# A change to a kernel

A Trainium2 kernel in Tile for eight cores. Each change is traced through the code before it is run; then its result is given, and at the end why.

## The inputs

From the reference program:

~~~python
kernel_name = 'mk_adaln_d1_jaxref_r8_75536b'
~~~

The reference program's inputs, by name, type and shape, before any split over the cores:

~~~text
L0_attn_hidden_states: bfloat16 [8, 256, 256]
L0_attn_wq: bfloat16 [256, 2048]
L0_attn_wk: bfloat16 [256, 512]
L0_attn_wv: bfloat16 [256, 512]
L0_attn_wo: bfloat16 [2048, 256]
L0_attn_query_scale: bfloat16 [128]
L0_attn_key_scale: bfloat16 [128]
L0_ffn_Wg: bfloat16 [8, 256, 256]
L0_ffn_Wu: bfloat16 [8, 256, 256]
L0_ffn_Wd: bfloat16 [8, 256, 256]
L0_ffn_Ga: bfloat16 [2, 256, 64]
L0_ffn_Gb: bfloat16 [2, 64, 256]
L0_ffn_Ua: bfloat16 [2, 256, 64]
L0_ffn_Ub: bfloat16 [2, 64, 256]
L0_ffn_Da: bfloat16 [2, 256, 64]
L0_ffn_Db: bfloat16 [2, 64, 256]
L0_ffn_Wr: bfloat16 [256, 8]
L0_ffn_temperature: bfloat16 [1]
L0_c: bfloat16 [8, 256]
L0_wmod: bfloat16 [256, 1536]
~~~

## The kernel

This version passes the check below.

~~~python
import math
import ml_dtypes
import numpy as np
import concourse.bass as bass
from concourse import mybir
from concourse.libnrt import PhysicalAddress, get_dma_mask_from_physical, logical_to_physical_core_id
BF = mybir.dt.bfloat16
FH = mybir.dt.float16
F32 = mybir.dt.float32
U32 = mybir.dt.uint32
A = mybir.AluOpType
AF = mybir.ActivationFunctionType
AX = mybir.AxisListType
ORDER = """
bn1 silu0 bn0 expw ba1 ba0 csh rsa csl csb_ mp.a rsb mr.a m1.a idb x32_ xh1 xh0 pT1 qkg_ pT0 hT1 hT0 A.k xl_ A.q01 raw.k cnt_ pwv_ sq.k m2.k A.q00
wvT_ raw.q01 red.k px_ sqa.q01 m1.q01 pow.k A.q11 m1.k m2.q01 ad.q01 raw.q11 M.0 pow.q01 eps.k rn.k sqa.q11 m1.q11 m2.q11 ad.q11 eps.q01 rn.q01 hb1
raw.q00 pow.q11 ad.k rp.ga sq.q00 m1.q00 A.q10 qn.k eps.q11 re.ga rn.q11 Me.0 rs.ga Av raw.q10 rt.ga ru.ga red.q00 M.1 sqa.q10 qn.q11 m2.q10 m1.q10
pow.q00 C.k ad.q10 Me.1 ev C.q11 m2.q00 T.k pow.q10 eps.q00 rn.q00 ad.q00 T.q11 pw.1 hb2 eps.q10 w16.1 S.12 rn.q10 wrf_ S.13 th.12 qn.q10 U.1 ex.12
mp.b pw.0 mr.b base.1 th.13 pm.12 C.q10 m1.b U.0 w16.0 T.q10 ex.13 mk.12 S.11 qn.q01 pv1.12 pm.13 th.11 S.10 rc1.12 dv1.12 pv0.12 ex.11 mk.13 rc0.12
C.q01 dv0.12 qn.q00 th.10 T.q01 pa.12 pm.11 S.03 ex.10 pv0.13 mk.11 aT.12 S.02 pm.10 base.0 th.03 pv0.11 rc0.13 dv0.13 wo.12 rc0.11 ex.03 pv1.11
dv0.11 mk.10 rc1.11 C.q00 dv1.11 th.02 pm.03 pv0.10 ex.02 T.q00 mk.03 rc0.10 pa.11 dv0.10 S.00 aT.11 pm.02 pv1.10 th.00 wo.11 mk.02 rc1.10 dv1.10
pv0.03 ex.00 pa.10 rc0.03 dv0.03 S.01 aT.10 pm.00 pv1.03 th.01 wo.10 rc1.03 mk.00 dv1.03 pv1.02 ex.01 pa.03 rc1.02 dv1.02 aT.03 pm.01 pv0.00 silu_warm
pv1.00 rc0.00 mk.01 dv0.00 wo.03 rc1.00 pv1.13 dv1.00 rc1.13 pv0.02 dv1.13 rc0.02 pv1.01 dv0.02 rc1.01 pa.02 dv1.01 aT.02 pa.13 wo.02 aT.13 pa.00
pv0.01 aT.00 wo.13 rc0.01 dv0.01 wo.00 x1a.1 pa.01 x1b.1 rp.gb aT.01 bn.1 re.gb wo.01 ba.1 rs.1 rs.gb x1a.0 xn.1 x1b.0 tp.1 bn.0 ba.0 h2f.1 rs.0 rt.gb
pl.1 h2.1 ru.gb tl.1 gu2.1 u.1 xn.0 inh.1 ua.1 ub.1 z1.1 rup.1 fb.1 tp.0 f2.1 mx.1 si2.1 ix.1 ixf.1 la.1 ma.1 mb.1 gu1.1 h2f.0 l1.1 mu2.1 h2.0 mc.1
la.0 fs.1 z2.1 si1.1 fz.1 gu0.1 w0.1 ws.1 l1.0 no.1 fd.1 fm.1 w1.1 mu1.1 pl.0 fr.1 gu0.0 tl.0 wt.1 u.0 inh.0 si0.1 z1.0 z2.0 ua.0 ub.0 mu0.1 rup.0
pb0.1 si0.0 fb.0 gu1.0 mx.0 fs.0 ix.0 wb0.1 f2.0 mu0.0 pb1.1 we0.1 si1.0 gu2.0 we1.1 wb1.1 ixf.0 mb.0 fz.0 w0.0 we2.1 dn0.1 si2.0 ws.0 no.0 ld.1 fd.0
fm.0 dn2.1 fr.0 dl.1 ma.0 mc.0 db.1 w1.0 dn1.1 wt.0 mu1.0 pb1.0 pb0.0 mu2.0 wb1.0 gu3.1 wb0.0 we2.0 we0.0 gu3.0 si3.1 we1.0 mu3.1 ld.0 si3.0 dn0.0
we3.1 dl.0 mu3.0 dn3.1 dn1.0 we3.0 y1.1 dn2.0 y2.1 db.0 dn3.0 send.1 y1.0 y2.0 send.0
"""
def input_shard_spec():
    return {
        "L0_attn_hidden_states": (("core_a", "core_b", "hbm"), None, None),
        "L0_c": (("core_a", "core_b", "hbm"), None),
    }
def _tables():
    S, D, W = 256, 128, 128
    half = D // 2
    inv = 1.0 / 10000.0 ** (np.arange(half, dtype=np.float32) / half)
    ang = np.outer(np.arange(S, dtype=np.float32), inv)
    cos = np.concatenate([np.cos(ang), np.cos(ang)], -1)
    sin = np.concatenate([np.sin(ang), -np.sin(ang)], -1)
    tok = lambda t: t.reshape(2, 128, D).transpose(1, 0, 2).reshape(128, 2 * D)
    pos = np.arange(S)
    win = (np.abs(pos[:, None] - pos[None, :]) <= W).astype(np.float32)
    cnt = win.sum(-1)
    winp = win.reshape(2, 128, S).transpose(1, 0, 2).reshape(128, 2 * S)
    h = np.concatenate([tok(cos), tok(sin), np.eye(128, dtype=np.float32), winp], 1).astype(np.float16)
    f = np.concatenate(
        [
            np.broadcast_to(1.0 / cnt, (128, S)),
            (1.0 / cnt).reshape(2, 128).T,
            cnt.reshape(2, 128).T,
            np.broadcast_to(np.arange(8), (128, 8)),
            np.eye(128),
        ],
        1,
    ).astype(np.float32)
    return h, f
def kernel(tc, ins, outs):
    nc = tc.nc
    v, s, g_, pe, sp = nc.vector, nc.scalar, nc.gpsimd, nc.tensor, nc.sync
    out = outs[0]
    tab_h, tab_f = _tables()
    d_h = nc.inline_tensor(tab_h, name="tab_h")
    d_f = nc.inline_tensor(tab_f, name="tab_f")
    i = {k[3:]: a for k, a in ins.items()}
    import contextlib
    es = contextlib.ExitStack()
    with es:
        wp = es.enter_context(tc.sbuf_pool(name="w", bufs=1))
        cp = es.enter_context(tc.sbuf_pool(name="c", bufs=1))
        rp = es.enter_context(tc.sbuf_pool(name="r", bufs=2))
        ps = es.enter_context(tc.psum_pool(name="ps", bufs=1))
        def big(name):
            return ps.tile([128, 1024], F32, name=name, tag="big", bufs=2)
        def mid(name, dt=F32):
            return ps.tile([128, 512 if dt == F32 else 1024], dt, name=name, tag="mid", bufs=2)
        warm = wp.tile([128, 1], F32, name="warm")
        v.memset(warm[:], 0.0)
        c_sb = wp.tile([128, 2], BF, name="c_sb")
        wk = wp.tile([128, 2, 512], BF, name="wk")
        tf = wp.tile([128, 396], F32, name="tf")
        qks = wp.tile([128, 2], BF, name="qks")
        x_sb = wp.tile([128, 2, 256], BF, name="x_sb")
        wmod_v = i["wmod"].rearrange("(p k) n -> p k n", k=2)
        wmod = wp.tile([128, 2, 1536], BF, name="wmod")
        th = wp.tile([128, 1152], FH, name="th")
        with tc.manual_schedule():
            s.dma_start(out=c_sb[:], in_=i["c"][0].rearrange("(p k) -> p k", k=2))
            s.dma_start(out=wk[:], in_=i["attn_wk"].rearrange("(k p) n -> p k n", p=128))
            s.activation(warm[:], warm[:], AF.Silu)
            sp.dma_start(out=x_sb[:], in_=i["attn_hidden_states"][0].rearrange("(t p) e -> p t e", p=128))
            sp.dma_start(out=wmod[:, :, 0:512], in_=wmod_v[:, :, 0:512])
            sp.dma_start(out=th[:, 0:640], in_=d_h[:, 0:640])
            sp.dma_start(out=qks[:, 0:1], in_=i["attn_query_scale"].rearrange("(p o) -> p o", o=1))
            sp.dma_start(out=qks[:, 1:2], in_=i["attn_key_scale"].rearrange("(p o) -> p o", o=1))
        wq = wp.tile([128, 2, 2048], BF, name="wq")
        wq_v = i["attn_wq"].rearrange("(k p) n -> p k n", p=128)
        wv = wp.tile([128, 2, 512], BF, name="wv")
        sp.dma_start(out=wq[:, :, 0:1024], in_=wq_v[:, :, 0:1024])
        sp.dma_start(out=wv[:], in_=i["attn_wv"].rearrange("(k p) n -> p k n", p=128))
        sp.dma_start(out=th[:, 640:1152], in_=d_h[:, 640:1152])
        sp.dma_start(out=tf[:], in_=d_f[:, :])
        sp.dma_start(out=wq[:, :, 1024:2048], in_=wq_v[:, :, 1024:2048])
        wo = wp.tile([128, 16, 256], BF, name="wo")
        sp.dma_start(out=wo[:], in_=i["attn_wo"].rearrange("(h p) n -> p h n", p=128))
        sp.dma_start(out=wmod[:, :, 512:1536], in_=wmod_v[:, :, 512:1536])
        wr = wp.tile([128, 2, 8], BF, name="wr")
        sp.dma_start(out=wr[:], in_=i["ffn_Wr"].rearrange("(k p) e -> p k e", p=128))
        temp = wp.tile([128, 1], BF, name="temp")
        sp.dma_start(out=temp[:], in_=i["ffn_temperature"].rearrange("(o p) -> o p", o=1).to_broadcast([128, 1]))
        wg = wp.tile([128, 8, 2, 256], BF, name="wg")
        wu = wp.tile([128, 8, 2, 256], BF, name="wu")
        wd = wp.tile([128, 8, 2, 256], BF, name="wd")
        gu_a = wp.tile([128, 2, 2, 128], BF, name="gu_a")
        gu_b = wp.tile([128, 2, 256], BF, name="gu_b")
        d_a = wp.tile([128, 2, 2, 64], BF, name="d_a")
        d_b = wp.tile([128, 256], BF, name="d_b")
        ev = lambda n: i[n].rearrange("e (k p) f -> p e k f", p=128)
        for lo, hi in ((0, 4), (4, 8)):
            for w_t, nm in ((wg, "ffn_Wg"), (wu, "ffn_Wu"), (wd, "ffn_Wd")):
                sp.dma_start(out=w_t[:, lo:hi], in_=ev(nm)[:, lo:hi])
        for e in range(2):
            sp.dma_start(out=gu_a[:, e, :, 0:64], in_=ev("ffn_Ga")[:, e])
            sp.dma_start(out=gu_a[:, e, :, 64:128], in_=ev("ffn_Ua")[:, e])
        sp.dma_start(out=gu_b[0:64], in_=i["ffn_Gb"].rearrange("e r f -> r e f"))
        sp.dma_start(out=gu_b[64:128], in_=i["ffn_Ub"].rearrange("e r f -> r e f"))
        for e in range(2):
            sp.dma_start(out=d_a[:, e], in_=ev("ffn_Da")[:, e])
        sp.dma_start(out=d_b[:], in_=i["ffn_Db"].rearrange("e r d -> (e r) d"))
        cos_t = th[:, 0:256].rearrange("p (t d) -> p t d", t=2)
        sin_t = th[:, 256:512].rearrange("p (t d) -> p t d", t=2)
        idh = th[:, 512:640]
        win = th[:, 640:1152].rearrange("p (k q) -> p k q", k=2)
        r0_row = tf[:, 0:256]
        r0_col = tf[:, 256:258]
        cnt_col = tf[:, 258:260]
        iota8 = tf[:, 260:268]
        idf = tf[:, 268:396]
        idb = wp.tile([128, 128], BF, name="idb")
        half_c = wp.tile([128, 8], F32, name="half_c")
        v.memset(half_c[:], 0.5)
        nhalf_c = wp.tile([128, 2], F32, name="nhalf_c")
        v.memset(nhalf_c[:], -0.5)
        u_bias = wp.tile([128, 1], F32, name="u_bias")
        v.memset(u_bias[:], (0.5 - 1.0 / math.e) / 0.6)
        T = {}
        def task(f):
            T[f.__name__] = f
            return f
        def reg(name, f):
            T[name] = f
        cs = cp.tile([128, 2], F32, name="cs")
        cs_hl = cp.tile([128, 2, 2], BF, name="cs_hl")
        reg("silu0", lambda: s.activation(cs[:], c_sb[:], AF.Silu))
        reg("expw", lambda: s.activation(warm[:], warm[:], AF.Exp))
        reg("csh", lambda: v.tensor_copy(cs_hl[:, :, 0], cs[:]))
        reg("csl", lambda: v.tensor_tensor(cs_hl[:, :, 1], cs[:], cs_hl[:, :, 0], op=A.subtract))
        reg("idb", lambda: v.tensor_copy(idb[:], idh))
        def mod_cols(cols, name):
            n = len(cols)
            pm = mid("pm_" + name)
            for j, c0 in enumerate(cols):
                for k in range(2):
                    pe.matmul(pm[:, 2 * j : 2 * j + 2], wmod[:, k, c0 : c0 + 128], cs_hl[:, k, :], start=(k == 0), stop=(k == 1), skip_group_check=True)
            return pm
        def mod_cols2(pm, m):
            n = m.shape[1]
            v.tensor_reduce(m[:], pm[:, 0 : 2 * n].rearrange("p (n h) -> p n h", h=2), axis=AX.X, op=A.add)
        mA = cp.tile([128, 4], F32, name="mA")
        mB = cp.tile([128, 4], F32, name="mB")
        pm_ = {}
        def mod_tasks(n, m, cols):
            def p():
                pm_[n] = mod_cols(cols, n)
            reg("mp." + n, p)
            reg("mr." + n, lambda: mod_cols2(pm_[n], m))
            reg("m1." + n, lambda: v.tensor_scalar(m[:, 2:4], m[:, 2:4], 1.0, None, op0=A.add))
        mod_tasks("a", mA, [0, 128, 256, 384])
        mod_tasks("b", mB, [768, 896, 1024, 1152])
        mv1 = cp.tile([128, 2, 2], F32, name="mv1")
        st1 = cp.tile([128, 2, 6], F32, name="st1")
        rs1 = cp.tile([128, 2], F32, name="rs1")
        xh = cp.tile([128, 2, 256], FH, name="xh")
        hT = cp.tile([128, 2, 256], FH, name="hT")
        pT_ = {}
        for t in range(2):
            reg("bn%d" % t, lambda t=t: v.bn_stats(st1[:, t], x_sb[:, t]))
            reg("ba%d" % t, lambda t=t: v.bn_aggr(mv1[:, t], st1[:, t]))
            reg("xh%d" % t, lambda t=t: v.tensor_scalar(xh[:, t], x_sb[:, t], mv1[:, t, 0:1], rs1[:, t : t + 1], op0=A.subtract, op1=A.mult))
        reg("rsa", lambda: g_.tensor_scalar(rs1[:], mv1[:, :, 1], 1e-5, None, op0=A.add))
        reg("rsb", lambda: g_.tensor_tensor(rs1[:], rs1[:], nhalf_c[:, 0:2], op=A.pow))
        def pT(k):
            pT_[k] = mid("pTx", FH)
            for t in range(2):
                pe.transpose(pT_[k][:, t * 128 : t * 128 + 128], xh[:, t, k * 128 : k * 128 + 128], idh)
        reg("pT0", lambda: pT(0))
        reg("pT1", lambda: pT(1))
        reg("hT0", lambda: s.activation(hT[:, 0], pT_[0][:, 0:256], AF.Identity, bias=mA[:, 0:1], scale=mA[:, 2:3]))
        reg("hT1", lambda: v.tensor_scalar(hT[:, 1], pT_[1][:, 0:256], mA[:, 3:4], mA[:, 1:2], op0=A.mult, op1=A.add))
        x32 = cp.tile([128, 2, 256], F32, name="x32")
        xl = cp.tile([128, 2, 256], FH, name="xl")
        @task
        def x32_():
            for t in range(2):
                g_.tensor_scalar(x32[:, t], x_sb[:, t], mv1[:, t, 0:1], rs1[:, t : t + 1], op0=A.subtract, op1=A.mult)
        @task
        def xl_():
            g_.tensor_tensor(xl[:], x32[:], xh[:], op=A.subtract)
        qk_g = cp.tile([128, 1], F32, name="qk_g")
        cs_b = cp.tile([128, 4, 128], BF, name="cs_b")
        @task
        def qkg_():
            v.tensor_tensor(qk_g[:], qks[:, 0:1], qks[:, 1:2], op=A.mult)
        @task
        def csb_():
            v.tensor_copy(cs_b[:], cs_hl[:].rearrange("p k h -> p (k h)")[:, :, None].to_broadcast([128, 4, 128]))
        b_, raw_, sq_, m1_, m2_, ss_, nr_, rn_, qn_, pq_, T_ = ({} for _ in range(11))
        def chunk(c):
            cos8 = cos_t[:, :, None, :].to_broadcast([128, 2, 4, 128]) if c == "k" else cos_t[:, int(c[1])][:, None, :].to_broadcast([128, 8, 128])
            sin8 = sin_t[:, :, None, :].to_broadcast([128, 2, 4, 128]) if c == "k" else sin_t[:, int(c[1])][:, None, :].to_broadcast([128, 8, 128])
            shp = (lambda a: a[:].rearrange("p (t h) d -> p t h d", t=2)) if c == "k" else (lambda a: a[:])
            def A_():
                b = big("b_" + c)
                for n in range(2):
                    t = n if c == "k" else int(c[1])
                    w_ap = wk if c == "k" else wq[:, :, (2 * int(c[2]) + n) * 512 : (2 * int(c[2]) + n) * 512 + 512]
                    for k in range(2):
                        pe.matmul(b[:, n * 512 : n * 512 + 512], hT[:, k, t * 128 : t * 128 + 128], w_ap[:, k], start=(k == 0), stop=(k == 1))
                b_[c] = b
            def raw():
                raw_[c] = rp.tile([128, 8, 128], FH, name="raw", bufs=3)
                s.activation(raw_[c][:].rearrange("p h d -> p (h d)"), b_[c][:], AF.Copy)
            def sq():
                sq_[c] = rp.tile([128, 8, 128], F32, name="sq", bufs=3)
                s.activation(sq_[c][:], raw_[c][:], AF.Square)
            def sqa():
                j_ = rp.tile([128, 8, 128], BF, name="sqj", bufs=2)
                ss_[c] = rp.tile([128, 8], F32, name="ss", bufs=3)
                for h in range(8):
                    s.activation(j_[:, h], raw_[c][:, h], AF.Square, accum_out=ss_[c][:, h : h + 1])
            def m1():
                m1_[c] = rp.tile([128, 8, 128], FH, name="m1", bufs=3)
                v.tensor_tensor(shp(m1_[c]), shp(raw_[c]), cos8, op=A.mult)
            def m2():
                m2_[c] = rp.tile([128, 8, 128], FH, name="m2", bufs=3)
                v.tensor_tensor(shp(m2_[c]), shp(raw_[c]), sin8, op=A.mult)
            def ad():
                f1, f2 = m1_[c], m2_[c]
                v.tensor_tensor(f1[:, :, 0:64], f1[:, :, 0:64], f2[:, :, 64:128], op=A.add)
                v.tensor_tensor(f1[:, :, 64:128], f1[:, :, 64:128], f2[:, :, 0:64], op=A.add)
            def red():
                ss_[c] = rp.tile([128, 8], F32, name="ss", bufs=3)
                v.tensor_reduce(ss_[c][:], sq_[c][:], axis=AX.X, op=A.add)
            def pow_():
                nr_[c] = rp.tile([128, 8], F32, name="nr", bufs=3)
                g_.tensor_tensor(nr_[c][:], ss_[c][:], half_c[:], op=A.pow)
            def eps():
                v.tensor_scalar(nr_[c][:], nr_[c][:], 1e-6, None, op0=A.add)
            def rn():
                rn_[c] = rp.tile([128, 8], F32, name="rn", bufs=3)
                v.reciprocal(rn_[c][:], nr_[c][:])
            def qn():
                qn_[c] = rp.tile([128, 8, 128], FH, name="qn", bufs=3)
                g_.tensor_tensor(qn_[c][:], m1_[c][:], rn_[c][:][:, :, None].to_broadcast([128, 8, 128]), op=A.mult)
            def qnv():
                qn_[c] = rp.tile([128, 8, 128], FH, name="qn", bufs=3)
                for h in range(8):
                    v.tensor_scalar(qn_[c][:, h], m1_[c][:, h], rn_[c][:, h : h + 1], None, op0=A.mult)
            def C_():
                pq_[c] = mid("pq_" + c, FH)
                for h in range(8):
                    pe.transpose(pq_[c][:, h * 128 : h * 128 + 128], qn_[c][:, h, :], idh)
            def T__():
                T_[c] = cp.tile([128, 8, 128], FH, name="T_" + c)
                of = T_[c][:].rearrange("p h q -> p (h q)")
                if c == "k":
                    s.activation(of, pq_[c][:], AF.Copy, scale=qk_g[:])
                else:
                    v.tensor_copy(of, pq_[c][:])
            def Ta():
                T_[c] = cp.tile([128, 8, 128], FH, name="T_" + c)
                s.activation(T_[c][:].rearrange("p h q -> p (h q)"), pq_[c][:], AF.Copy)
            for nm, f in (("A", A_), ("raw", raw), ("sq", sq), ("sqa", sqa), ("m1", m1), ("m2", m2), ("ad", ad), ("red", red), ("pow", pow_), ("eps", eps), ("rn", rn), ("qn", qn), ("qnv", qnv), ("C", C_), ("T", T__), ("Ta", Ta)):
                reg(nm + "." + c, f)
        for c in ("k", "q00", "q01", "q10", "q11"):
            chunk(c)
        v1 = cp.tile([128, 2, 4, 130], FH, name="v1")
        w16 = cp.tile([128, 2, 4, 130], FH, name="w16")
        base = cp.tile([128, 2, 4, 128], F32, name="base")
        pw_ = {}
        @task
        def cnt_():
            g_.memset(v1[:, :, :, 128:129], 1.0)
            for t in range(2):
                g_.tensor_copy(w16[:, t, :, 128:129], cnt_col[:, t : t + 1][:, :, None].to_broadcast([128, 4, 1]))
        @task
        def Av():
            b = big("b_v")
            for t in range(2):
                for k in range(2):
                    pe.matmul(b[:, t * 512 : t * 512 + 512], hT[:, k, t * 128 : t * 128 + 128], wv[:, k], start=(k == 0), stop=(k == 1))
            b_["v"] = b
        @task
        def ev():
            s.activation(v1[:, :, :, 0:128], b_["v"][:].rearrange("p (t h d) -> p t h d", t=2, h=4), AF.Copy)
        def win_sum(t):
            def pw():
                pw_[t] = mid("pw%d" % t)
                for k in range(2):
                    pe.matmul(pw_[t][:], win[:, k, t * 128 : t * 128 + 128], v1[:, k, :, 0:128], start=(k == 0), stop=(k == 1))
            def w16f():
                s.activation(w16[:, t, :, 0:128], pw_[t][:].rearrange("p (h d) -> p h d", h=4), AF.Copy)
            def basef():
                g_.tensor_scalar(base[:, t], w16[:, t, :, 0:128], r0_col[:, t : t + 1], None, op0=A.mult)
            reg("pw.%d" % t, pw)
            reg("w16.%d" % t, w16f)
            reg("base.%d" % t, basef)
        win_sum(0)
        win_sum(1)
        hb = cp.tile([128, 2, 256], F32, name="hb")
        wvT = cp.tile([128, 4, 256], BF, name="wvT")
        M32 = cp.tile([128, 2, 256], F32, name="M32")
        pu_ = {}
        @task
        def px_():
            px = pu_["px"] = mid("px")
            for e in range(2):
                n = 0
                for src in (xh, xl):
                    for k in range(2):
                        pe.matmul(px[:, e * 256 : e * 256 + 256], src[:, k, e * 128 : e * 128 + 128], win[:, k, :], start=(n == 0), stop=(n == 3))
                        n += 1
        @task
        def hb1():
            v.tensor_tensor(hb[:], pu_["px"][:].rearrange("p (e q) -> p e q", e=2), r0_row[:, None, :].to_broadcast([128, 2, 256]), op=A.mult)
        @task
        def hb2():
            for e in range(2):
                g_.tensor_scalar(hb[:, e], hb[:, e], mA[:, 2 + e : 3 + e], mA[:, e : e + 1], op0=A.mult, op1=A.add)
        @task
        def pwv_():
            p = pu_["pwv"] = mid("pwv", BF)
            for k in range(2):
                for h in range(4):
                    pe.transpose(p[:, h * 256 + k * 128 : h * 256 + k * 128 + 128], wv[:, k, h * 128 : h * 128 + 128], idb[:])
        @task
        def wvT_():
            v.tensor_copy(wvT[:].rearrange("p h e -> p (h e)"), pu_["pwv"][:])
        def m_half(e):
            def M():
                pu_[e] = mid("pM")
                for h in range(16):
                    pe.matmul(pu_[e][:, 0:256], wvT[:, h // 4, e * 128 : e * 128 + 128], wo[:, h, :], start=(h == 0), stop=(h == 15))
            def Me():
                s.activation(M32[:, e], pu_[e][:, 0:256], AF.Copy)
            reg("M.%d" % e, M)
            reg("Me.%d" % e, Me)
        m_half(0)
        m_half(1)
        row = {}
        def mod_row(c0, name):
            def p():
                pm = pu_[name] = mid("pr_" + name)
                for k in range(2):
                    for h in range(2):
                        pe.matmul(pm[:, 0:256], cs_b[:, 2 * k + h, :], wmod[:, k, c0 : c0 + 256], start=(k == 0 and h == 0), stop=(k == 1 and h == 1))
            r = row[name] = cp.tile([128, 256], F32, name="row_" + name)
            sg = cp.tile([128, 256], F32, name="sg_" + name)
            ab = cp.tile([128, 256], F32, name="ab_" + name)
            reg("rp." + name, p)
            reg("re." + name, lambda: s.activation(ab[:], pu_[name][:, 0:256], AF.Abs))
            reg("rs." + name, lambda: v.tensor_scalar(sg[:], pu_[name][:, 0:256], 0.0, 2.0, op0=A.is_ge, op1=A.mult))
            reg("rt." + name, lambda: v.tensor_scalar(sg[:], sg[:], -1.0, None, op0=A.add))
            reg("ru." + name, lambda: v.scalar_tensor_tensor(r[:], ab[:], 0.25, sg[:], op0=A.max, op1=A.mult))
        mod_row(512, "ga")
        mod_row(1280, "gb")
        rt = cp.tile([128, 1], F32, name="rt")
        wrf = cp.tile([128, 2, 8], F32, name="wrf")
        @task
        def wrf_():
            v.reciprocal(rt[:], temp[:])
            v.tensor_scalar(wrf[:], wr[:], rt[:], None, op0=A.mult)
        acc_, S_, t_, e_, p_, pv_, rsm_, dev_, pa_, aT_ = ({} for _ in range(10))
        def tok_tile(t):
            def U():
                acc_[t] = ps.tile([128, 512], F32, name="acc%d" % t, tag="acc", bufs=2)
                for e in range(2):
                    pe.matmul(acc_[t][:, 0:256], hb[:, e, t * 128 : t * 128 + 128], M32[:, e, :], start=(e == 0), stop=False, skip_group_check=True)
            reg("U.%d" % t, U)
        def unit(t, g):
            u = "%d%d" % (t, g)
            nq = "q%d%d" % (t, g // 2)
            def S():
                S_[u] = big("S")
                for k in range(2):
                    pe.matmul(S_[u][:, k * 512 : k * 512 + 512], T_["k"][:, k * 4 + g, :], T_[nq][:, (g % 2) * 4 : (g % 2) * 4 + 4, :], start=True, stop=True)
            def th_():
                t_[u] = rp.tile([128, 1024], F32, name="t32", bufs=2)
                s.activation(t_[u][:], S_[u][:], AF.Tanh, scale=1.0 / (50.0 * math.sqrt(128.0)))
            def ex():
                e_[u] = rp.tile([128, 1024], F32, name="e32", bufs=2)
                s.activation(e_[u][:], t_[u][:], AF.Exp, scale=50.0)
            def pm():
                p_[u] = rp.tile([128, 2, 4, 128], FH, name="p16", bufs=3)
                v.tensor_scalar(p_[u][:].rearrange("p k h q -> p (k h q)"), e_[u][:], -1.0, None, op0=A.add)
            def mk():
                k = 1 - t
                a = p_[u][:, k]
                g_.affine_select(a, a, pattern=[[0, 4], [-1 if t else 1, 128]], compare_op=A.is_ge, fill=0.0, base=0, channel_multiplier=1 if t else -1)
            def pv(x):
                p = pv_[u, x] = mid("pv")
                pvv = p[:, 0:258].rearrange("p (h d) -> p h d", h=2)
                pe.matmul(pvv, idh, w16[:, t, g, 0:129][:, None, :].to_broadcast([128, 2, 129]), start=True, stop=False, skip_group_check=True)
                for k in (t, 1 - t):
                    for h in range(2):
                        pe.matmul(pvv[:, h, :], p_[u][:, k, 2 * x + h, :], v1[:, k, g, 0:129], start=False, stop=(k == 1 - t), skip_group_check=True)
            def rc(x):
                rsm_[u, x] = rp.tile([128, 2], F32, name="rsm", bufs=4)
                v.reciprocal(rsm_[u, x][:], pv_[u, x][:, 0:258].rearrange("p (h d) -> p h d", h=2)[:, :, 128])
            def dv(x):
                if u not in dev_:
                    dev_[u] = rp.tile([128, 4, 128], FH, name="dev", bufs=3)
                pvv = pv_[u, x][:, 0:258].rearrange("p (h d) -> p h d", h=2)
                for h in range(2):
                    v.scalar_tensor_tensor(dev_[u][:, 2 * x + h, :], pvv[:, h, 0:128], rsm_[u, x][:, h : h + 1], base[:, t, g, :], op0=A.mult, op1=A.subtract)
            def pa():
                pa_[u] = mid("pa", FH)
                for h in range(4):
                    pe.transpose(pa_[u][:, h * 128 : h * 128 + 128], dev_[u][:, h, :], idh)
            def aT():
                aT_[u] = rp.tile([128, 4, 128], FH, name="aT", bufs=3)
                s.activation(aT_[u][:].rearrange("p h q -> p (h q)"), pa_[u][:, 0:512], AF.Copy)
            def aTv():
                aT_[u] = rp.tile([128, 4, 128], FH, name="aT", bufs=3)
                v.tensor_copy(aT_[u][:].rearrange("p h q -> p (h q)"), pa_[u][:, 0:512])
            def wo_():
                for h in range(4):
                    pe.matmul(acc_[t][:, 0:256], aT_[u][:, h, :], wo[:, g * 4 + h, :], start=False, stop=(g == 3 and h == 3), skip_group_check=True)
            for nm, f in (("S", S), ("th", th_), ("ex", ex), ("pm", pm), ("mk", mk), ("pa", pa), ("aT", aT), ("aTv", aTv), ("wo", wo_)):
                reg(nm + "." + u, f)
            for x in range(2):
                reg("pv%d.%s" % (x, u), lambda x=x: pv(x))
                reg("rc%d.%s" % (x, u), lambda x=x: rc(x))
                reg("dv%d.%s" % (x, u), lambda x=x: dv(x))
        for t in range(2):
            tok_tile(t)
            for g in range(4):
                unit(t, g)
        LOW, CEN = 0.5 - math.log(4.0 / 3.0), 1.0 / math.e
        def tail(t):
            sm = lambda n, w=8, dt=F32: cp.tile([128, w], dt, name="%s_%d" % (n, t))
            x1 = sm("x1", 256)
            st, mv, rs = sm("st", 6), sm("mv", 2), sm("rs", 1)
            xn = sm("xn", 256)
            h2 = cp.tile([128, 2, 128], BF, name="h2_%d" % t)
            h2f = cp.tile([128, 2, 128], F32, name="h2f_%d" % t)
            D = {}
            R = lambda n, f: reg("%s.%d" % (n, t), f)
            cols = lambda k: (mB[:, k : k + 1], mB[:, 2 + k : 3 + k])
            R("x1a", lambda: v.tensor_tensor(x1[:], acc_[t][:, 0:256], row["ga"][:], op=A.mult))
            R("x1b", lambda: v.tensor_tensor(x1[:], x1[:], x_sb[:, t], op=A.add))
            R("bn", lambda: v.bn_stats(st[:], x1[:]))
            R("ba", lambda: v.bn_aggr(mv[:], st[:]))
            def rs_():
                g_.tensor_scalar(rs[:], mv[:, 1:2], 1e-5, None, op0=A.add)
                g_.tensor_tensor(rs[:], rs[:], nhalf_c[:, 0:1], op=A.pow)
            R("rs", rs_)
            R("xn", lambda: v.tensor_scalar(xn[:], x1[:], mv[:, 0:1], rs[:], op0=A.subtract, op1=A.mult))
            def tp():
                D["p"] = mid("pT2")
                for k in range(2):
                    pe.transpose(D["p"][:, k * 128 : k * 128 + 128], xn[:, k * 128 : k * 128 + 128], idf)
            R("tp", tp)
            def h2f_():
                for k in range(2):
                    b, sc = cols(k)
                    v.tensor_scalar(h2f[:, k], D["p"][:, k * 128 : k * 128 + 128], sc, b, op0=A.mult, op1=A.add)
            R("h2f", h2f_)
            R("h2", lambda: s.activation(h2[:], h2f[:], AF.Copy))
            def pl():
                D["l"] = mid("pl")
                for k in range(2):
                    pe.matmul(D["l"][:, 0:8], h2f[:, k], wrf[:, k, :], start=(k == 0), stop=(k == 1))
            R("pl", pl)
            tl, u, inh, z, ua, rup, fb, mx, fz, f2, w0, ixf, ma, mb = (sm(n) for n in ("tl", "u", "inh", "z", "ua", "rup", "fb", "mx", "fz", "f2", "w0", "ixf", "ma", "mb"))
            ix = sm("ix", 8, U32)
            ws, no, fs = sm("ws", 1), sm("no", 1), sm("fs", 1)
            wtb = sm("wtb", 8, BF)
            R("tl", lambda: s.activation(tl[:], D["l"][:, 0:8], AF.Tanh, scale=0.5))
            R("u", lambda: s.activation(u[:], tl[:], AF.Tanh, scale=0.5 / 0.6, bias=u_bias[:]))
            R("inh", lambda: v.tensor_scalar(inh[:], tl[:], 0.5, 0.5, op0=A.mult, op1=A.add))
            R("z1", lambda: v.tensor_scalar(z[:], inh[:], LOW, None, op0=A.is_ge))
            R("z2", lambda: v.scalar_tensor_tensor(z[:], inh[:], 0.5, z[:], op0=A.is_le, op1=A.mult))
            R("ua", lambda: v.scalar_tensor_tensor(ua[:], u[:], -1.0, u[:], op0=A.mult, op1=A.max))
            R("ub", lambda: v.tensor_scalar(ua[:], ua[:], 1.0, None, op0=A.add))
            R("rup", lambda: v.reciprocal(rup[:], ua[:]))
            R("fb", lambda: v.tensor_scalar(fb[:], rup[:], 2.0, -1.0, op0=A.mult, op1=A.add))
            R("mx", lambda: v.max(mx[:], fb[:]))
            R("fz", lambda: v.tensor_tensor(fz[:], fb[:], z[:], op=A.mult))
            R("f2", lambda: v.tensor_tensor(f2[:], fb[:], fb[:], op=A.mult))
            R("ix", lambda: v.max_index(ix[:], mx[:], fb[:]))
            R("w0", lambda: v.tensor_tensor(w0[:], f2[:], fz[:], op=A.mult))
            R("ixf", lambda: v.tensor_copy(ixf[:, 0:2], ix[:, 0:2]))
            R("ws", lambda: v.tensor_reduce(ws[:], w0[:], axis=AX.X, op=A.add))
            R("ma", lambda: v.scalar_tensor_tensor(ma[:], iota8, ixf[:, 0:1], fb[:], op0=A.is_equal, op1=A.mult))
            R("mb", lambda: v.scalar_tensor_tensor(mb[:], iota8, ixf[:, 1:2], fb[:], op0=A.is_equal, op1=A.mult))
            R("no", lambda: v.tensor_scalar(no[:], ws[:], 1e-8, None, op0=A.is_lt))
            R("fs", lambda: v.tensor_tensor(fs[:], mx[:, 0:1], mx[:, 1:2], op=A.add))
            R("mc", lambda: v.tensor_tensor(ma[:], ma[:], mb[:], op=A.add))
            R("fd", lambda: v.scalar_tensor_tensor(fs[:], fs[:], no[:], ws[:], op0=A.mult, op1=A.add))
            R("w1", lambda: v.scalar_tensor_tensor(w0[:], ma[:], no[:], w0[:], op0=A.mult, op1=A.add))
            R("fm", lambda: v.tensor_scalar(fs[:], fs[:], 1e-8, None, op0=A.max))
            R("fr", lambda: v.reciprocal(fs[:], fs[:]))
            R("wt", lambda: v.tensor_scalar(wtb[:], w0[:], fs[:], None, op0=A.mult))
            wb = cp.tile([128, 8, 128], BF, name="wb_%d" % t)
            def pb(q):
                D["b", q] = mid("pb")
                for e in range(4):
                    n = q * 4 + e
                    pe.matmul(D["b", q][:, e * 128 : e * 128 + 128], wtb[:, n : n + 1].to_broadcast([128, 128]), idb[:], start=(e == 0), stop=True, skip_group_check=True)
            for q in range(2):
                R("pb%d" % q, lambda q=q: pb(q))
                R("wb%d" % q, lambda q=q: s.activation(wb[:, q * 4 : q * 4 + 4, :].rearrange("p e q -> p (e q)"), D["b", q][:], AF.Copy))
            l1 = [cp.tile([128, 128], BF, name="l1_%d%d" % (t, e)) for e in range(2)]
            dl = cp.tile([128, 128], BF, name="dl_%d" % t)
            sg_, m_ = {}, {}
            def la():
                D["la"] = mid("pl1")
                for e in range(2):
                    for k in range(2):
                        pe.matmul(D["la"][:, e * 128 : e * 128 + 128], gu_a[:, e, k, :], h2[:, k, :], start=(k == 0), stop=(k == 1))
            R("la", la)
            def l1f():
                for e in range(2):
                    s.activation(l1[e][:], D["la"][:, e * 128 : e * 128 + 128], AF.Copy)
            R("l1", l1f)
            def gu(p):
                b = D["gu", p] = big("ffn")
                for half, wt_, lr in ((0, wg, slice(0, 64)), (1, wu, slice(64, 128))):
                    for n in range(2):
                        e = 2 * p + n
                        for ft in range(2):
                            c0 = half * 512 + n * 256 + ft * 128
                            fs_ = slice(ft * 128, ft * 128 + 128)
                            for k in range(2):
                                pe.matmul(b[:, c0 : c0 + 128], wt_[:, e, k, fs_], h2[:, k, :], start=(k == 0), stop=(k == 1 and p > 0))
                            if p == 0:
                                pe.matmul(b[:, c0 : c0 + 128], gu_b[lr, e, fs_], l1[e][lr, :], start=False, stop=True)
            def si(p):
                sg_[p] = rp.tile([128, 512], BF, name="sgate", bufs=3)
                s.activation(sg_[p][:], D["gu", p][:, 0:512], AF.Silu)
            def mu(p):
                m_[p] = cp.tile([128, 2, 2, 128], BF, name="mid_%d%d" % (t, p))
                v.tensor_tensor(m_[p][:].rearrange("p e f q -> p (e f q)"), D["gu", p][:, 512:1024], sg_[p][:], op=A.mult)
            def we(p):
                v.tensor_tensor(m_[p][:], m_[p][:], wb[:, 2 * p : 2 * p + 2, :][:, :, None, :].to_broadcast([128, 2, 2, 128]), op=A.mult)
            def dn(p):
                if p == 0:
                    D["acc"] = ps.tile([128, 512], F32, name="accF%d" % t, tag="acc", bufs=2)
                for n in range(2):
                    for ft in range(2):
                        pe.matmul(D["acc"][:, 0:256], m_[p][:, n, ft, :], wd[:, 2 * p + n, ft, :], start=(p == 0 and n == 0 and ft == 0), stop=(p == 3 and n == 1 and ft == 1), skip_group_check=True)
            for p in range(4):
                R("gu%d" % p, lambda p=p: gu(p))
                R("si%d" % p, lambda p=p: si(p))
                R("mu%d" % p, lambda p=p: mu(p))
                R("we%d" % p, lambda p=p: we(p))
                R("dn%d" % p, lambda p=p: dn(p))
            def ld():
                D["ld"] = mid("pl2")
                for e in range(2):
                    rows = slice(64 * e, 64 * e + 64)
                    for ft in range(2):
                        pe.matmul(D["ld"][rows, 0:128], d_a[:, e, ft, :], m_[0][:, e, ft, :], start=(ft == 0), stop=(ft == 1), skip_group_check=True)
            R("ld", ld)
            R("dl", lambda: s.activation(dl[:], D["ld"][:, 0:128], AF.Copy))
            R("db", lambda: pe.matmul(D["acc"][:, 0:256], dl[:], d_b[:], start=False, stop=False, skip_group_check=True))
            y = sm("y", 256)
            R("y1", lambda: v.tensor_tensor(y[:], D["acc"][:, 0:256], row["gb"][:], op=A.mult))
            R("y2", lambda: v.tensor_tensor(yo[:, t], y[:], x1[:], op=A.add))
        yo = cp.tile([128, 2, 256], BF, name="yo")
        tail(0)
        tail(1)
        reg("silu_warm", lambda: s.activation(warm[:], warm[:], AF.Silu))
        got = [cp.tile([128, 7, 256], BF, name="got%d" % t) for t in range(2)]
        out_v = out.rearrange("r (t p) e -> t p r e", p=128)
        def send(cc, t):
            for arm in tc.SwitchCoreId([mybir.EngineType.Pool, mybir.EngineType.SP]):
                first = arm.logical - arm.logical % 8
                phys = [logical_to_physical_core_id(first + r, arm.node_id_4) for r in range(8)]
                rank = arm.logical % 8
                if rank == 0:
                    if t == 0:
                        cc.wait_entry_barrier(synchronizes=[got[0][:], got[1][:]])
                    sp.dma_start(out=out_v[t, :, 0], in_=yo[:, t])
                    n = sum(get_dma_mask_from_physical(phys[r], phys[0]).bit_count() for r in range(1, 8))
                    cc.wait_inc(cc.sems[t], n, acquire=[got[t][:]])
                    sp.dma_start(out=out_v[t, :, 1:8], in_=got[t][:])
                else:
                    to = PhysicalAddress.from_phys(phys[0], node_id=arm.node_id_4)
                    cc.remote_dma(
                        got[t][:, rank - 1],
                        yo[:, t],
                        remote_sem=cc.sems[t],
                        pid=to.pnc,
                        routing_id=to.rid,
                        dma_engine_mask=get_dma_mask_from_physical(phys[rank], phys[0]),
                    )
        with tc.collective(replica_groups=[list(range(8))], shared_outs=[got[0][:], got[1][:]], sems=2) as cc:
            reg("send.0", lambda: send(cc, 0))
            reg("send.1", lambda: send(cc, 1))
            with tc.manual_schedule():
                for n in ORDER.split():
                    T[n]()
~~~

## The check

Each version is built for the chip and then run in the instruction-level simulator with its race detector on. The run must end, and the outputs must be finite and agree with the reference within bounds. A version can fail by a data race, a semaphore race, a deadlock, NaN or inf, wrong values, a read of memory that it has not written, or a refusal by the build. The simulator fills memory that was never written with NaN and refuses most reads of bytes that still belong to an earlier tile. Tile gives a tile its slot at its first write; tiles of one tag take their slots in the order in which the code first writes them, while other ready work may be reordered; a deadlock over slots is found when the kernel is built.

## Change 1, to the kernel above

~~~diff
--- before.py
+++ after.py
@@ -12,21 +12,21 @@
 AF = mybir.ActivationFunctionType
 AX = mybir.AxisListType
 ORDER = """
-bn1 silu0 bn0 expw ba1 ba0 csh rsa csl csb_ mp.a rsb mr.a m1.a idb x32_ xh1 xh0 pT1 qkg_ pT0 hT1 hT0 A.k xl_ A.q01 raw.k cnt_ pwv_ sq.k m2.k A.q00
-wvT_ raw.q01 red.k px_ sqa.q01 m1.q01 pow.k A.q11 m1.k m2.q01 ad.q01 raw.q11 M.0 pow.q01 eps.k rn.k sqa.q11 m1.q11 m2.q11 ad.q11 eps.q01 rn.q01 hb1
-raw.q00 pow.q11 ad.k rp.ga sq.q00 m1.q00 A.q10 qn.k eps.q11 re.ga rn.q11 Me.0 rs.ga Av raw.q10 rt.ga ru.ga red.q00 M.1 sqa.q10 qn.q11 m2.q10 m1.q10
-pow.q00 C.k ad.q10 Me.1 ev C.q11 m2.q00 T.k pow.q10 eps.q00 rn.q00 ad.q00 T.q11 pw.1 hb2 eps.q10 w16.1 S.12 rn.q10 wrf_ S.13 th.12 qn.q10 U.1 ex.12
-mp.b pw.0 mr.b base.1 th.13 pm.12 C.q10 m1.b U.0 w16.0 T.q10 ex.13 mk.12 S.11 qn.q01 pv1.12 pm.13 th.11 S.10 rc1.12 dv1.12 pv0.12 ex.11 mk.13 rc0.12
-C.q01 dv0.12 qn.q00 th.10 T.q01 pa.12 pm.11 S.03 ex.10 pv0.13 mk.11 aT.12 S.02 pm.10 base.0 th.03 pv0.11 rc0.13 dv0.13 wo.12 rc0.11 ex.03 pv1.11
-dv0.11 mk.10 rc1.11 C.q00 dv1.11 th.02 pm.03 pv0.10 ex.02 T.q00 mk.03 rc0.10 pa.11 dv0.10 S.00 aT.11 pm.02 pv1.10 th.00 wo.11 mk.02 rc1.10 dv1.10
-pv0.03 ex.00 pa.10 rc0.03 dv0.03 S.01 aT.10 pm.00 pv1.03 th.01 wo.10 rc1.03 mk.00 dv1.03 pv1.02 ex.01 pa.03 rc1.02 dv1.02 aT.03 pm.01 pv0.00 silu_warm
-pv1.00 rc0.00 mk.01 dv0.00 wo.03 rc1.00 pv1.13 dv1.00 rc1.13 pv0.02 dv1.13 rc0.02 pv1.01 dv0.02 rc1.01 pa.02 dv1.01 aT.02 pa.13 wo.02 aT.13 pa.00
-pv0.01 aT.00 wo.13 rc0.01 dv0.01 wo.00 x1a.1 pa.01 x1b.1 rp.gb aT.01 bn.1 re.gb wo.01 ba.1 rs.1 rs.gb x1a.0 xn.1 x1b.0 tp.1 bn.0 ba.0 h2f.1 rs.0 rt.gb
-pl.1 h2.1 ru.gb tl.1 gu2.1 u.1 xn.0 inh.1 ua.1 ub.1 z1.1 rup.1 fb.1 tp.0 f2.1 mx.1 si2.1 ix.1 ixf.1 la.1 ma.1 mb.1 gu1.1 h2f.0 l1.1 mu2.1 h2.0 mc.1
-la.0 fs.1 z2.1 si1.1 fz.1 gu0.1 w0.1 ws.1 l1.0 no.1 fd.1 fm.1 w1.1 mu1.1 pl.0 fr.1 gu0.0 tl.0 wt.1 u.0 inh.0 si0.1 z1.0 z2.0 ua.0 ub.0 mu0.1 rup.0
-pb0.1 si0.0 fb.0 gu1.0 mx.0 fs.0 ix.0 wb0.1 f2.0 mu0.0 pb1.1 we0.1 si1.0 gu2.0 we1.1 wb1.1 ixf.0 mb.0 fz.0 w0.0 we2.1 dn0.1 si2.0 ws.0 no.0 ld.1 fd.0
-fm.0 dn2.1 fr.0 dl.1 ma.0 mc.0 db.1 w1.0 dn1.1 wt.0 mu1.0 pb1.0 pb0.0 mu2.0 wb1.0 gu3.1 wb0.0 we2.0 we0.0 gu3.0 si3.1 we1.0 mu3.1 ld.0 si3.0 dn0.0
-we3.1 dl.0 mu3.0 dn3.1 dn1.0 we3.0 y1.1 dn2.0 y2.1 db.0 dn3.0 send.1 y1.0 y2.0 send.0
+pe_warm bn1 bn0 silu0 ba0 ba1 expw csh rsa csl csb_ rsb pe_wfree mp.a idb mr.a x32_ xh0 xh1 qkg_ m1.a pT0 pT1 hT0 hT1 A.k xl_ raw.k sq.k m2.k A.q01
+m1.k red.k A.q00 raw.q01 cnt_ ad.k pow.k px_ raw.q00 m1.q01 m2.q01 sq.q01 A.q10 hb1 sq.q00 red.q01 Av hb2 raw.q10 red.q00 pwv_ pow.q01 ev A.q11 eps.k
+rn.k wvT_ sqa.q10 pow.q00 pw.1 eps.q01 rn.q01 ad.q01 M.0 m2.q00 qn.q01 eps.q00 rn.q00 w16.1 m1.q00 raw.q11 qnv.k pw.0 Me.0 pow.q10 m1.q11 w16.0 C.q01
+sqa.q11 m2.q11 M.1 T.q01 base.0 eps.q10 rn.q10 ad.q11 ad.q00 pow.q11 C.k Me.1 m1.q10 rp.ga T.k wrf_ U.1 m2.q10 qn.q00 re.ga eps.q11 rn.q11 rs.ga S.02
+ad.q10 S.03 th.02 rt.ga mp.b qn.q11 ru.ga C.q00 mr.b th.03 m1.b rp.gb T.q00 U.0 re.gb ex.03 rs.gb qn.q10 S.01 rt.gb ru.gb ex.02 C.q11 pm.03 S.00 T.q11
+th.01 mk.03 C.q10 pm.02 base.1 th.00 pv1.03 T.q10 S.13 rc1.03 ex.00 dv1.03 pv0.03 mk.02 S.10 rc0.03 dv0.03 th.13 pv0.02 pm.00 pv1.02 ex.01 rc0.02 S.11
+mk.00 dv0.02 rc1.02 th.11 dv1.02 pv1.00 rc1.00 pa.02 dv1.00 ex.11 aTv.02 pv0.00 pm.01 ex.13 pa.03 wo.02 rc0.00 mk.01 dv0.00 th.10 aTv.03 pa.00 pm.11
+pv0.01 aT.00 pm.13 S.12 mk.11 ex.10 pv1.01 rc0.01 mk.13 dv0.01 wo.00 th.12 rc1.01 pm.10 pv1.13 dv1.01 wo.03 mk.10 ex.12 rc1.13 pa.01 dv1.13 aT.01
+pm.12 pv0.10 silu_warm pv0.11 rc0.10 mk.12 dv0.10 wo.01 rc0.11 pv1.11 dv0.11 rc1.11 pv1.10 dv1.11 rc1.10 pv0.13 dv1.10 rc0.13 pa.10 dv0.13 aT.10 x1a.0
+pa.13 x1b.0 pv1.12 aT.13 bn.0 wo.10 rc1.12 ba.0 dv1.12 pv0.12 rs.0 pa.11 rc0.12 dv0.12 wo.13 aT.11 xn.0 pa.12 tp.0 aT.12 wo.11 h2f.0 wo.12 h2.0 pl.0
+x1a.1 la.0 tl.0 gu1.0 u.0 inh.0 l1.0 z1.0 z2.0 x1b.1 bn.1 gu0.0 si1.0 ba.1 ua.0 rs.1 ub.0 rup.0 mu1.0 xn.1 gu2.0 fb.0 si0.0 mx.0 fz.0 f2.0 fs.0 ix.0
+w0.0 mu0.0 tp.1 si2.0 ws.0 gu3.0 no.0 h2f.1 fd.0 mu2.0 h2.1 pl.1 fm.0 si3.0 fr.0 ixf.0 gu2.1 mb.0 ma.0 tl.1 u.1 mc.0 mu3.0 la.1 w1.0 si2.1 inh.1 gu3.1
+wt.0 ua.1 z1.1 l1.1 z2.1 mu2.1 pb0.0 ub.1 si3.1 rup.1 gu0.1 fb.1 f2.1 wb0.0 mx.1 fz.1 fs.1 ix.1 ixf.1 ma.1 mb.1 we0.0 mc.1 we1.0 pb1.0 si0.1 ld.0 w0.1
+ws.1 dn0.0 wb1.0 no.1 w1.1 fd.1 dl.0 dn1.0 fm.1 we3.0 fr.1 db.0 wt.1 dn3.0 we2.0 mu0.1 pb0.1 dn2.0 mu3.1 wb0.1 pb1.1 we0.1 gu1.1 wb1.1 y1.0 y2.0 we3.1
+dn0.1 send.0 si1.1 we2.1 ld.1 mu1.1 dn2.1 dl.1 db.1 we1.1 dn3.1 dn1.1 y1.1 y2.1 send.1
 """
 def input_shard_spec():
     return {
@@ -78,6 +78,8 @@
             return ps.tile([128, 512 if dt == F32 else 1024], dt, name=name, tag="mid", bufs=2)
         warm = wp.tile([128, 1], F32, name="warm")
         v.memset(warm[:], 0.0)
+        idle = wp.tile([128, 512], BF, name="idle")
+        v.memset(idle[:], 0.0)
         c_sb = wp.tile([128, 2], BF, name="c_sb")
         wk = wp.tile([128, 2, 512], BF, name="wk")
         tf = wp.tile([128, 396], F32, name="tf")
@@ -114,7 +116,8 @@
         wu = wp.tile([128, 8, 2, 256], BF, name="wu")
         wd = wp.tile([128, 8, 2, 256], BF, name="wd")
         gu_a = wp.tile([128, 2, 2, 128], BF, name="gu_a")
-        gu_b = wp.tile([128, 2, 256], BF, name="gu_b")
+        gu_b = wp.tile([128, 2, 2, 256], BF, name="gu_b")
+        g_.memset(gu_b[:], 0.0)
         d_a = wp.tile([128, 2, 2, 64], BF, name="d_a")
         d_b = wp.tile([128, 256], BF, name="d_b")
         ev = lambda n: i[n].rearrange("e (k p) f -> p e k f", p=128)
@@ -124,8 +127,8 @@
         for e in range(2):
             sp.dma_start(out=gu_a[:, e, :, 0:64], in_=ev("ffn_Ga")[:, e])
             sp.dma_start(out=gu_a[:, e, :, 64:128], in_=ev("ffn_Ua")[:, e])
-        sp.dma_start(out=gu_b[0:64], in_=i["ffn_Gb"].rearrange("e r f -> r e f"))
-        sp.dma_start(out=gu_b[64:128], in_=i["ffn_Ub"].rearrange("e r f -> r e f"))
+        sp.dma_start(out=gu_b[0:64, 0], in_=i["ffn_Gb"].rearrange("e r f -> r e f"))
+        sp.dma_start(out=gu_b[64:128, 1], in_=i["ffn_Ub"].rearrange("e r f -> r e f"))
         for e in range(2):
             sp.dma_start(out=d_a[:, e], in_=ev("ffn_Da")[:, e])
         sp.dma_start(out=d_b[:], in_=i["ffn_Db"].rearrange("e r d -> (e r) d"))
@@ -151,6 +154,12 @@
             return f
         def reg(name, f):
             T[name] = f
+        def pe_warm(n):
+            b = big("b_warm")
+            for _ in range(n):
+                pe.matmul(b[:, 0:512], idle[:, 0:128], idle[:], start=True, stop=True)
+        reg("pe_wfree", lambda: None)
+        reg("pe_warm", lambda: pe_warm(9))
         cs = cp.tile([128, 2], F32, name="cs")
         cs_hl = cp.tile([128, 2, 2], BF, name="cs_hl")
         reg("silu0", lambda: s.activation(cs[:], c_sb[:], AF.Silu))
@@ -360,12 +369,12 @@
         m_half(0)
         m_half(1)
         row = {}
-        def mod_row(c0, name):
+        def mod_row(c0, name, parts):
             def p():
                 pm = pu_[name] = mid("pr_" + name)
                 for k in range(2):
-                    for h in range(2):
-                        pe.matmul(pm[:, 0:256], cs_b[:, 2 * k + h, :], wmod[:, k, c0 : c0 + 256], start=(k == 0 and h == 0), stop=(k == 1 and h == 1))
+                    for h in range(parts):
+                        pe.matmul(pm[:, 0:256], cs_b[:, 2 * k + h, :], wmod[:, k, c0 : c0 + 256], start=(k == 0 and h == 0), stop=(k == 1 and h == parts - 1))
             r = row[name] = cp.tile([128, 256], F32, name="row_" + name)
             sg = cp.tile([128, 256], F32, name="sg_" + name)
             ab = cp.tile([128, 256], F32, name="ab_" + name)
@@ -374,8 +383,8 @@
             reg("rs." + name, lambda: v.tensor_scalar(sg[:], pu_[name][:, 0:256], 0.0, 2.0, op0=A.is_ge, op1=A.mult))
             reg("rt." + name, lambda: v.tensor_scalar(sg[:], sg[:], -1.0, None, op0=A.add))
             reg("ru." + name, lambda: v.scalar_tensor_tensor(r[:], ab[:], 0.25, sg[:], op0=A.max, op1=A.mult))
-        mod_row(512, "ga")
-        mod_row(1280, "gb")
+        mod_row(512, "ga", 2)
+        mod_row(1280, "gb", 1)
         rt = cp.tile([128, 1], F32, name="rt")
         wrf = cp.tile([128, 2, 8], F32, name="wrf")
         @task
@@ -476,9 +485,9 @@
             def h2f_():
                 for k in range(2):
                     b, sc = cols(k)
-                    v.tensor_scalar(h2f[:, k], D["p"][:, k * 128 : k * 128 + 128], sc, b, op0=A.mult, op1=A.add)
+                    s.activation(h2f[:, k], D["p"][:, k * 128 : k * 128 + 128], AF.Identity, bias=b, scale=sc)
             R("h2f", h2f_)
-            R("h2", lambda: s.activation(h2[:], h2f[:], AF.Copy))
+            R("h2", lambda: v.tensor_copy(h2[:], h2f[:]))
             def pl():
                 D["l"] = mid("pl")
                 for k in range(2):
@@ -538,7 +547,7 @@
             R("l1", l1f)
             def gu(p):
                 b = D["gu", p] = big("ffn")
-                for half, wt_, lr in ((0, wg, slice(0, 64)), (1, wu, slice(64, 128))):
+                for half, wt_ in ((0, wg), (1, wu)):
                     for n in range(2):
                         e = 2 * p + n
                         for ft in range(2):
@@ -547,7 +556,7 @@
                             for k in range(2):
                                 pe.matmul(b[:, c0 : c0 + 128], wt_[:, e, k, fs_], h2[:, k, :], start=(k == 0), stop=(k == 1 and p > 0))
                             if p == 0:
-                                pe.matmul(b[:, c0 : c0 + 128], gu_b[lr, e, fs_], l1[e][lr, :], start=False, stop=True)
+                                pe.matmul(b[:, c0 : c0 + 128], gu_b[:, half, e, fs_], l1[e][:], start=False, stop=True)
             def si(p):
                 sg_[p] = rp.tile([128, 512], BF, name="sgate", bufs=3)
                 s.activation(sg_[p][:], D["gu", p][:, 0:512], AF.Silu)
~~~

### Trace

1. Inventory of the diff.
- `ORDER` is rewritten. This permutes every use of tags `big` (2), `mid` (2), `acc` (2) and the `rp` rings, `p16` (3) among them. It adds `pe_warm`, `pe_wfree`, `qnv.k`, `aTv.02/03`, `sq.q01` and `red.q01`, and puts `send.0` first.
- `idle` is a new [128,512] bf16 tile, memset on Vector.
- `gu_b` becomes [128,2,2,256], zero-filled on Pool; its two DMAs write `[0:64, 0]` and `[64:128, 1]`.
- `pe_warm` makes nine matmuls into a `big` tile.
- `mod_row` gains `parts`: 2 for `ga`, 1 for `gb`.
- `h2f` moves to Scalar and `h2` to Vector.
- `gu` uses full K=128 with `gu_b[:, half, e, fs_]`.

2. Is `idle` written before it is read? `v.memset(idle[:], 0.0)` precedes it. Each matmul writes 512 fp32, one bank, with start and stop set. The result is never read, so only the slot matters.

3. Is the padded `gu_b` right? For half 0, rows 64–127 are zero, so those rows of `l1` (finite copies of PSUM) add nothing. Half 1 mirrors this. The memset overlaps the DMAs, and Tile tracks that write-after-write. The destination [64,2,256] matches `r e f`. The algebra is unchanged.

4. `h2f` uses `AF.Identity` with [128,1] fp32 bias and scale, PSUM in and SBUF out, the form `hT0` already has. `h2` is an SBUF-to-SBUF cast on Vector. Both are legal, and `h2f` precedes `h2` and `pl` in both tiles.

5. `mod_row` with `parts=1`: stop comes at k=1, h=0, so the group closes. The low half of `cs` is dropped for `gb`, a relative error of at most 2^-9 per term. The gate is `max(ab, 0.25)*sg`, so a value very near 0 could change sign. Roughly half a column would be expected to flip over 8 cores × 256 columns. That is a mild risk to values; the bound is not printed.

6. `big` ring: pe_warm, A.k, A.q01, A.q00, A.q10, Av, A.q11, S.02, S.03, S.01, S.00, S.13, S.10, S.11, S.12. Before each, the reader of the tile two back has been listed: `raw.k` before A.q00, `raw.q10` before A.q11, `th.03` before S.00, `th.10` before S.12. In the tail, `mu1.0` precedes gu2.0, `mu0.0` precedes gu3.0, and `mu3.1` precedes gu1.1. No wait points forward.

7. `acc` ring: U.1, U.0, dn0.0, dn0.1. `x1a.0` and `x1a.1` are both listed before dn0.0. `dn2.0` comes after the stop in `dn3.0`, but the Trainium skill says `last_mm` has no observable effect, and y1.0 follows dn2.0.

8. `t32`, 2 slots: th.02, th.03, th.01, th.00, th.13. th.13 precedes ex.01 on Scalar. Does th.13 need th.01's slot? Under a rotating ring it would, and Scalar would wait on itself. The passing order shows slots are not rotated: there `pm.03` comes with pm.13 still held, since `pv1.13` is far later, while pm.11 is already free. So any free slot serves. th.00's is free because `ex.00` is listed earlier. It closes.

9. `p16`, `bufs=3`, written by `pm` on Vector and freed when both `pv0` and `pv1` of that unit are done. The pm order is 03, 02, 00, 01, 11, 13, 10, 12.
- pm.01: both pv of 03 and of 02 are listed earlier, so a slot is free.
- pm.11: 00 and 01 are the only earlier units that could still be live.
- pm.13: 00 has finished, leaving 01, 11 and 13, three slots.
- pm.10: `pv0.01 ... pv1.01` are listed before it, freeing 01. Live: 11, 13, 10.
- pm.12: between pm.10 and pm.12 the only pv is `pv1.13`. Unit 13 still wants `pv0.13`, unit 11 wants both, unit 10 wants both. All three slots are held.

10. Is that wait satisfiable without Vector? The passing order also had such a wait: at `pm.02`, units 13, 10 and 03 were live, and `pv1.10` freed one. It could run because both `mid` tiles ahead of it (pv0.10, pa.11) had readers listed before `pm.02`. Here the `mid` tiles at pm.12 are pv1.13 (`dv1.13` earlier, freed) and pa.01 (`aT.01` on Scalar earlier, freed). Tensor then runs:
- `pv0.10` takes one mid slot; unit 10 still lacks pv1.10.
- `pv0.11` takes the other; unit 11 still lacks pv1.11.
- `wo.01` needs only aT.01.
- `pv1.11` needs a third mid slot. The two are held until `rc0.10 dv0.10` or `rc0.11 dv0.11`.

11. All four of those are Vector work listed after `pm.12`: `pm.12 pv0.10 silu_warm pv0.11 rc0.10 mk.12 dv0.10 wo.01 rc0.11 pv1.11`. With Vector held in listed order, pm.12 waits for pv1.11 (or the later pv1.10 or pv0.13). pv1.11 waits for dv0.10, and dv0.10 waits behind pm.12. The cycle is closed. Could `rc0.10` pass pm.12? It is independent and ready, so a free scheduler could move it. However, these tasks are traced inside `with tc.manual_schedule():`, whose purpose with `ORDER` is to fix the sequence. The body of `manual_schedule` is not printed.

12. `mid` elsewhere: mp.a, pT0, pT1, px_, pwv_, pw.1, M.0, pw.0, C.q01, M.1, C.k, rp.ga, mp.b, C.q00, rp.gb, C.q11, C.q10 each follow the readers of the tile two back. After pm.12 the rest also hold: `aT.10` before pv1.12, `tl.1` before pb0.0, `dl.0` before pb1.1.

13. `m1.q11` needs a slot freed, and `qnv.k`, the last reader of m1.k, is listed before it; raw.q10 follows sq.k, m1.k and m2.k. `e32`: ex.13 follows pm.01. `dev`: dv1.12 follows pa.10. All close.

14. Sends: `send.0` now brings the entry wait first on rank 0. No Pool compute remains after it, and the peers' transfers do not depend on rank 0's later work.

15. Weighing: the slot cycle at pm.12 is certain if listed order binds Vector, and it would be met at build. The `gb` sign risk comes second. The forecast is a deadlock over `p16` against `mid`, with the remaining doubt resting on whether Vector work may be reordered.

Verdict before the run: it deadlocks (chance of passing: 27 in 100).

### Result

The version deadlocked.

~~~text
concourse.bass_interp.DeadlockException: Deadlock detected!
Tile p16_834 (needed by I-835, InstTensorScalarPtr from kernel.py::416) is waiting for a slot of tag 'p16' (without tag= or offset=, a tile's tag is its name) of pool 'r' (bufs=3); all of that tag's slots are held by p16_767, p16_777, p16_805.
Tile pv_861 (needed by I-862, InstMatmult from kernel.py::424) is waiting for a slot of tag 'mid' of pool 'ps' (bufs=2); all of that tag's slots are held by pv_836, pv_843.
If the tiles on a line above must be live at the same time, raise bufs= for their tag or give some of them another tag.
Core 0, ins I-850, InstReciprocal from kernel.py::430 deadlocked waiting for instruction I-835, InstTensorScalarPtr from kernel.py::416 to start in instruction I-850
Core 0, ins I-851, InstTensorScalarAffineSelect from kernel.py::420 deadlocked waiting for instruction I-835, InstTensorScalarPtr from kernel.py::416 to complete in instruction I-851
Core 0, ins I-853, InstTensorScalarPtr from kernel.py::436 deadlocked waiting for instruction I-850, InstReciprocal from kernel.py::430 to complete in instruction I-853
Core 0, ins I-854, InstTensorScalarPtr from kernel.py::436 deadlocked waiting for instruction I-850, InstReciprocal from kernel.py::430 to complete in instruction I-854
Core 0, ins I-854, InstTensorScalarPtr from kernel.py::436 deadlocked waiting for instruction I-853, InstTensorScalarPtr from kernel.py::436 to start in instruction I-854
Core 0, ins I-860, InstReciprocal from kernel.py::430 deadlocked waiting for instruction I-850, InstReciprocal from kernel.py::430 to start in instruction I-860
Core 0, ins I-860, InstReciprocal from kernel.py::430 deadlocked waiting for instruction I-854, InstTensorScalarPtr from kernel.py::436 to start in instruction I-860
Core 0, ins I-863, InstMatmult from kernel.py::427 deadlocked waiting for instruction I-862, InstMatmult from kernel.py::424 to start in instruction I-863
[cut]
~~~

## Trying a fix

Steps 9 to 11 found this fault. In the message, p16_834 is `pm.12`, with p16_767, p16_777 and p16_805 holding the ring; pv_861 is `pv1.11`, blocked by pv_836 and pv_843. I-850, `rc0.10`, waits behind I-835. `pm.12` must follow `dv0.10` and `pv1.11` in `ORDER`.

~~~diff
--- before.py
+++ after.py
@@ -21,5 +21,5 @@
 mk.00 dv0.02 rc1.02 th.11 dv1.02 pv1.00 rc1.00 pa.02 dv1.00 ex.11 aTv.02 pv0.00 pm.01 ex.13 pa.03 wo.02 rc0.00 mk.01 dv0.00 th.10 aTv.03 pa.00 pm.11
 pv0.01 aT.00 pm.13 S.12 mk.11 ex.10 pv1.01 rc0.01 mk.13 dv0.01 wo.00 th.12 rc1.01 pm.10 pv1.13 dv1.01 wo.03 mk.10 ex.12 rc1.13 pa.01 dv1.13 aT.01
-pm.12 pv0.10 silu_warm pv0.11 rc0.10 mk.12 dv0.10 wo.01 rc0.11 pv1.11 dv0.11 rc1.11 pv1.10 dv1.11 rc1.10 pv0.13 dv1.10 rc0.13 pa.10 dv0.13 aT.10 x1a.0
+pv0.10 silu_warm pv0.11 rc0.10 dv0.10 wo.01 rc0.11 pv1.11 dv0.11 rc1.11 pv1.10 dv1.11 pm.12 rc1.10 mk.12 pv0.13 dv1.10 rc0.13 pa.10 dv0.13 aT.10 x1a.0
 pa.13 x1b.0 pv1.12 aT.13 bn.0 wo.10 rc1.12 ba.0 dv1.12 pv0.12 rs.0 pa.11 rc0.12 dv0.12 wo.13 aT.11 xn.0 pa.12 tp.0 aT.12 wo.11 h2f.0 wo.12 h2.0 pl.0
 x1a.1 la.0 tl.0 gu1.0 u.0 inh.0 l1.0 z1.0 z2.0 x1b.1 bn.1 gu0.0 si1.0 ba.1 ua.0 rs.1 ub.0 rup.0 mu1.0 xn.1 gu2.0 fb.0 si0.0 mx.0 fz.0 f2.0 fs.0 ix.0
~~~

`dv0.10` now frees a `mid` slot for `pv1.11`, whose completion frees unit 11's `p16` slot before `pm.12` needs it. `mk.12` still follows `pm.12` and precedes `pv1.12`. No tile is added, and the later `mid`, `big`, `dev`, `aT` and `sgate` uses follow the readers that free their slots. What remains is the value risk of the one-part `gb` gate, which the deadlock hid, and the reordered sends. Chance of passing: 85 in 100.

The patched version passed the check.

The passing run confirms that moving `pm.12` closes the wait and shows the one-part `gb` gate within the check's bounds; the patched version was not run on a chip. The patch cures the fault and keeps the rest of the change. "`pm.12` must follow `dv0.10` and `pv1.11`" overstates: the base order lists `pm.02` before the `pv1.10` that frees it. Placed after `dv1.11`, it gives up its place ahead of `rc0.11`, `dv0.11`, `rc1.11` and `dv1.11`.

## Why change 1 failed

Vector keeps listed order, as the message shows, so a write that waits for a slot holds everything listed behind it. A slot wait may rest on matmuls listed later only if those matmuls can get their own slots and inputs without Vector work listed behind the wait.

Before the change, `pm.02` also met three live units of `p16`. It was protected because `dv0.10` and `aT.11` were listed before it: both `mid` slots were free, and `pv1.10` released unit 10.

On a chip. The build stops while the instructions are being ordered, so no program exists and nothing reaches a chip.

The trace in hindsight. The trace's forecast was right, and by the real cause; steps 9 to 11 decided it. One number in the trace is false without touching the deadlock: step 5 bounds the relative error per term by 2^-9, but bf16 keeps eight significant bits, so rounding to nearest can err by up to about 2^-8.

Step 5 also rested on a guess: "Roughly half a column would be expected to flip" has no derivation from printed data. The failing version deadlocked, so its result said nothing of the values. The patched version keeps `mod_row(1280, "gb", 1)` and passed, so whatever error it brings stays within the bounds on these inputs; whether any sign flipped is not shown.

Step 11 left open whether a scheduler could move `rc0.10` past `pm.12`, since the body of `manual_schedule` is not printed. The first message settles it, and step 15's remaining doubt falls with it.

To carry over. When a manual order is rewritten, count at each write to a ring of slots the tiles that still have an access to come, then follow what each instruction that could free a slot needs: if every one of them needs something, an input or a slot of a second tag, that only work listed after the blocked write on the same in-order engine can supply, the order deadlocks.
